# A change to a kernel

A Trainium2 kernel in raw Bass. Each change is traced through the code before it is run; then its result is given, and at the end why.

## The inputs

The reference program's inputs, by name, type and shape:

~~~text
L0_attn_x: float32 [4, 1024, 256]
L0_attn_norm1_w: float32 [256]
L0_attn_Wx: float32 [256, 256]
L0_attn_Wy: float32 [256, 256]
L0_attn_conv_w: float32 [4, 256]
L0_attn_conv_b: float32 [256]
L0_attn_Wi: float32 [256, 256]
L0_attn_Wa: float32 [256, 256]
L0_attn_lam: float32 [256]
L0_attn_Wo: float32 [256, 256]
L0_attn_norm2_w: float32 [256]
L0_attn_Wg: float32 [256, 1024]
L0_attn_Wu: float32 [256, 1024]
L0_attn_Wd: float32 [1024, 256]
L0_ffn_W1: float32 [256, 1024]
L0_ffn_b1: float32 [1024]
L0_ffn_W2: float32 [1024, 256]
L0_ffn_b2: float32 [256]
~~~

## The kernel

This version passes the check below. Parts that the changes do not touch are left out, as marked.

~~~python
from contextlib import ExitStack
import concourse.bass as bass
from concourse import mybir
FP32 = mybir.dt.float32
FP32R = mybir.dt.float32r
ACT = mybir.ActivationFunctionType
ALU = mybir.AluOpType
P = 128
T = 512
TT = T // P
TAPS = 4
LOOKBACK = TAPS - 1
# ... lines 13 to 16 left out
SLOTS = 2
LAG_UP = 10
LAG_DOWN = 11
DMA = 16
def griffin_mlp_kernel(nc, x, norm1_w, Wx, Wy, conv_w, conv_b, Wi, Wa, lam, Wo, norm2_w, Wg, Wu, Wd,
                       W1, b1, W2, b2, out):
    B, S, D = x.shape
    H = Wg.shape[1]
    KD = D // P
    KH = H // P
    PAIRS = TT // 2
# ... lines 28 to 33 left out
    with ctx:
        def sb(name, shape, dt=FP32):
            return ctx.enter_context(nc.sbuf_tensor(name, shape, dt))
        def sem(name):
            return ctx.enter_context(nc.semaphore(name))
# ... lines 39 to 45 left out
        with nc.sbuf_tensor("first_tT", [P, 2, KD, T], FP32) as raw:
            first_tT = [raw[:, c, :, :] for c in range(2)]
        with nc.sbuf_tensor("raw_2", [P, WIDTH], FP32) as raw:
# ... lines 49 to 53 left out
        with nc.sbuf_tensor("raw_xyai", [P, 4, KD * D], FP32) as raw:
# ... lines 55 to 60 left out
        xs = [sb(f"xs{i}", [P, TT, D]) for i in range(2)]
        h1 = [sb("h1_0", [P, TT, D])]
        with nc.sbuf_tensor("raw_o", [P, KD * D], FP32) as raw:
            raw_of["o"] = raw[:, :]
        h1.append(sb("h1_1", [P, TT, D]))
        with nc.sbuf_tensor("raw_1", [P, WIDTH], FP32) as raw:
            raw_of["1"] = raw[:, :]
        rows = [sb(f"row{i}", [P, TT, D]) for i in range(2)]
        normed = sb("normed", [P, TT, D])
        xb = sb("xb", [P, KD, T])
# ... lines 71 to 74 left out
        with nc.sbuf_tensor("raw_gud", [P, 3, WIDTH], FP32) as raw:
# ... lines 76 to 83 left out
        VECS = {"n1": 0, "cb": 2, "lam": 4, "n2": 6, "cw": 8, "b1": 16}
        NV = 16 + KH
        vec_rows = sb("vec_rows", [NV, P])
        vecs = sb("vecs", [P, NV])
# ... lines 88 to 91 left out
        sp = sb("sp", [P, 5, KD])
        ss1 = sb("ss1", [P, TT])
        ss2 = sb("ss2", [P, TT])
        rstd1 = sb("rstd1", [P, TT])
# ... lines 96 to 99 left out
        xv = sb("xv", [P, KD, LOOKBACK + T])
        xtail = sb("xtail", [P, KD, LOOKBACK])
        h_last = sb("h_last", [P, KD])
        psum = [ctx.enter_context(nc.psum_tensor(f"psum{i}", [P, T], FP32)) for i in range(8)]
        GATE, UP, DOWN, SECOND, MIX = 0, 1, 2, 4, 6
        def vec(name, m):
            return vecs[:, VECS[name] + m:VECS[name] + m + 1]
# ... lines 107 to 112 left out
        def pair_of(tile, q):
            return tile[:, 2 * q:2 * q + 2, :].rearrange("p t d -> p (t d)")
        def gate_bank(r):
            return psum[SECOND] if r in (1, 3, 5) else psum[GATE]
        def up_bank(r):
            return psum[SECOND + 1] if r in (1, 3, 5) else psum[UP]
        def x_squares(c):
# ... lines 120 to 125 stand in the diff
            return psum[bank + q][:, :].rearrange("p (f t) -> p f t", f=KD)
        def taps_done(c, step, m):
            return m * LOOKBACK + step + 1 if c == 0 else 6 * c + step * KD + m + 1
        LAST = CHUNKS - 1
        STEPS = 2 * KH
        def step_cols(i):
            return slice((i // SLOTS) % 2 * (T // 2), ((i // SLOTS) % 2 + 1) * (T // 2))
        def step_bank(i):
            return psum[(GATE, UP, MIX, MIX + 1)[i % 4]][:, 0:T // 2]
        def last_sum(tt):
            return psum[SECOND][:, 0:D] if tt == TT - 1 else psum[DOWN + tt // 2][:, (tt % 2) * D:(tt % 2 + 1) * D]
        vecs_loaded = sem("vecs_loaded")
        b2_loaded = sem("b2_loaded")
        w_loaded = {n: sem(f"w_{n}_loaded") for n in dram}
# ... lines 140 to 145 left out
        vecs_ready = sem("vecs_ready")
        lam_step = sem("lam_step")
        lam_abs = sem("lam_abs")
        lam_exp = sem("lam_exp")
        x_loaded = [sem(f"x_loaded{i}") for i in range(2)]
        x0_loaded = [sem(f"x0_loaded{q}") for q in range(PAIRS)]
        out_stored = [sem(f"out_stored{i}") for i in range(2)]
        x_squared = sem("x_squared")
        rms1_ms = sem("rms1_ms")
        rms1_rstd = sem("rms1_rstd")
# ... lines 156 to 161 stand in the diff
        xhead_ready = sem("xhead_ready")
        xraw_ready = sem("xraw_ready")
        xtail_saved = sem("xtail_saved")
        tap_done = sem("tap_done")
        taps_added = sem("taps_added")
        xb_hi_ready = sem("xb_hi_ready")
        xb_lo_ready = sem("xb_lo_ready")
        wa_done = sem("wa_done")
        wi_done = sem("wi_done")
# ... lines 171 to 182 left out
        hy_ready = sem("hy_ready")
# ... lines 184 to 189 left out
        rms2_rstd = sem("rms2_rstd")
# ... lines 191 to 227 left out
        def _(sync):
# ... lines 229 to 240 left out
            def store_out(c):
                for q in range(PAIRS):
                    sync.wait_ge(out_ready, 4 * c + 2 * q + 2)
                    at = c * PAIRS + q
# ... lines 245 to 270 left out
            for tiles in (slice(0, 2), slice(2, 3), slice(3, 4)):
                sync.wait_ge(out_ready, TT * LAST + tiles.stop)
                at = LAST * PAIRS + tiles.start // 2
                cols = slice(tiles.start % 2, (tiles.stop - 1) % 2 + 1)
# ... lines 275 to 279 left out
        def _(pe):
            def product_step(dst, n, m, k, hi, lo):
                cols = slice(m * P, (m + 1) * P)
# ... lines 283 to 285 left out
            def product(dst, n, m, hi, lo):
                for k in range(KD):
                    last = product_step(dst, n, m, k, hi, lo)
# ... lines 289 to 293 left out
            def transposed(src, done, bank=MIX):
                for f in range(KD):
                    for tt in range(TT):
                        last = nc.tensor.transpose(psum[bank + f][:, tt * P:(tt + 1) * P],
                                                   src[:, tt, f * P:(f + 1) * P], ident[:, :])
                    last.then_inc(done, 1)
            def transposed_by_pairs(src, c, ready, done, bank, fillers):
                for q in range(PAIRS):
                    pe.wait_ge(ready, 4 * c + 2 * q + 2)
                    for tt in (2 * q, 2 * q + 1):
                        for f in range(KD):
                            last = nc.tensor.transpose(pair_bank(bank, q)[:, f, (tt % 2) * P:(tt % 2 + 1) * P],
                                                       src[:, tt, f * P:(f + 1) * P], ident[:, :])
                    last.then_inc(done, 1)
                    keep_running(fillers[q], SECOND)
            def half_bank(bank, tt):
                return psum[bank + tt // 2][:, (tt % 2) * D:(tt % 2 + 1) * D]
            def toks(tt):
                return slice(tt * P, (tt + 1) * P)
# ... lines 313 to 316 left out
            def transpose_t(c):
                pe.wait_ge(uT_lo_ready, 2 * c)
                pe.wait_ge(t_ready, 4 * c + 4)
                transposed(normed, tT_done)
            def raw_weight(n):
                return raw_of[n].rearrange("p (k n) -> p k n", k=KD)
            def raw_step(dst, n, m, k, moving):
                return nc.tensor.matmul(dst, raw_weight(n)[:, k, m * P:(m + 1) * P], moving[:, k, :], start=(k == 0),
                                        stop=(k == KD - 1))
            def raw_product(bank, n, moving, done):
                for m in range(KD):
# ... lines 328 to 343 stand in the diff
                        if q == 0:
                            pe.wait_ge(hy_ready, k + 1)
                        for tt in (2 * q, 2 * q + 1):
                            last = nc.tensor.matmul(half_bank(bank, tt), gy[:, k, toks(tt)], raw_weight("o")[:, k, :],
                                                    start=k == 0 and tt % 2 == 0, stop=k == KD - 1,
                                                    skip_group_check=True)
                    last.then_inc(wo_done, 1)
            def mix_x(c, ms=range(KD)):
                pe.wait_ge(tT_lo_ready, 2 * (c - 2) + 2)
                for m in ms:
                    if c == 2:
                        pe.wait_ge(h1_ready, 2 * (c - 1) + m + 1)
                    product(psum[MIX + m][:, :], "x", m, tT_hi, tT_lo).then_inc(wx_done, 1)
            def mix_decay(c, bank=MIX):
# ... lines 358 to 360 left out
                for m in range(KD):
                    product(psum[bank + m][:, :], "a", m, mT_hi, mT_lo).then_inc(wa_done, 1)
            def mix_input(c, bank=MIX):
                for m in range(KD):
                    if bank == MIX:
                        pe.wait_ge(tanh_a_ready, 2 * c + m + 1)
                    product(psum[bank + m][:, :], "i", m, mT_hi, mT_lo).then_inc(wi_done, 1)
            def mix_y(c, bank=MIX):
                for m in range(KD):
                    if bank == MIX:
                        pe.wait_ge(tanh_i_ready, 2 * c + m + 1)
                    product(psum[bank + m][:, :], "y", m, tT_hi, tT_lo).then_inc(wy_done, 1)
            def mix_out(c, bank=MIX):
                pe.wait_ge(hy_lo_ready, 2 * (c - 1) + 2)
                for tt in range(TT):
                    for k in range(KD):
                        last = product_by_tokens(half_bank(bank, tt), "o", k, mT_hi[:, k, toks(tt)],
# ... lines 378 to 408 left out
            def down(r):
# ... lines 410 to 415 left out
                for tt in range(TT):
                    last = product_by_tokens(half_bank(DOWN, tt), "d", m, gu_hi[:, r % SLOTS, toks(tt)],
# ... lines 418 to 421 left out
            def step_up(i):
# ... lines 423 to 431 left out
                cols = slice(m * P, (m + 1) * P)
                for k in range(KD):
# ... lines 434 to 437 left out
                    last = nc.tensor.matmul(step_bank(i), w_lo["1"][:, k, cols], x1T_hi[:, k, half(q)], start=False,
# ... lines 439 to 455 left out
            def last_second():
# ... lines 457 to 478 left out
                for tt in (2, 3):
                    for i in (STEPS - 2, STEPS - 1):
                        pe.wait_ge(step_lo_ready, i + 1)
                        last = step_tile(i, tt)
# ... lines 483 to 497 left out
            def mlp_down(w):
# ... lines 499 to 502 left out
                for tt in range(TT):
                    last = product_by_tokens(half_bank(SECOND, tt), "2", m, hid_hi[:, w % SLOTS, toks(tt)],
# ... lines 505 to 563 left out
                if mixing and m == 5 and p >= 1:
                    mix_out(n)
            def keep_running(times, bank):
                for _ in range(times):
                    nc.tensor.matmul(psum[bank][:, 0:P], ident[:, :], ident[:, :], start=True, stop=True)
            pe.wait_ge(ident_ready, 1)
            keep_running(8, SECOND)
# ... lines 571 to 591 stand in the diff
            pe.wait_ge(gy_ready, KD)
            raw_product(DOWN, "y", first_tT[1], wy_done)
            transposed_by_pairs(normed, 0, u_ready, uT_done, GATE, (0, 5))
            for r in range(KH):
                first_period(r)
            for r in range(KH, UNITS):
                round_of(r)
# ... lines 599 to 601 left out
        def _(act):
            def square_first_x():
                for q in range(PAIRS):
                    act.wait_ge(x0_loaded[q], DMA)
                    for tt in (2 * q, 2 * q + 1):
                        last = nc.scalar.activation(flat(decay)[:, tt * D:(tt + 1) * D], xs[0][:, tt, :], ACT.Square,
                                                    accum_out=ss1[:, tt:tt + 1])
                    last.then_inc(x_squared, 1)
            def square_x(c):
                act.wait_ge(x_loaded[c % 2], (c // 2 + c % 2) * DMA)
# ... lines 612 to 614 left out
                for tt in range(TT):
                    last = nc.scalar.activation(flat(decay)[:, tt * D:(tt + 1) * D], xs[c % 2][:, tt, :], ACT.Square,
                                                accum_out=ss1[:, tt:tt + 1])
                last.then_inc(x_squared, 1)
            def third_norm_t():
                act.wait_ge(uT_done, 2)
                act.wait_ge(rms1_rstd, x_squares(2))
                for tt in range(TT):
                    nc.scalar.activation(normed[:, tt, :], xs[0][:, tt, :], ACT.Copy,
                                         scale=rstd1[:, tt:tt + 1]).then_inc(t_ready, 1)
            def split_hi(dst, done, ready, c, bank=MIX):
                for f in range(KD):
                    act.wait_ge(done, 2 * c + f + 1)
                    nc.scalar.activation(dst[:, f, :], psum[bank + f][:, :], ACT.Copy).then_inc(ready, 1)
            def split_hi_by_pairs(dst, c, bank, done, ready):
# ... lines 630 to 639 stand in the diff
                                     scale=vec("cw", LOOKBACK * KD + m)).then_inc(tap_done, 1)
            def xb_hi(c, ms=range(KD)):
                for m in ms:
                    act.wait_ge(taps_added, taps_done(c, LOOKBACK - 1, m))
                    nc.scalar.activation(mT_hi[:, m, :], xb[:, m, :], ACT.Copy).then_inc(xb_hi_ready, 1)
            def tanh_decay(c, bank=MIX):
                act.wait_ge(x_squared, x_squares(2 if c == 1 else max(c, 1)))
                for m in range(KD):
                    act.wait_ge(wa_done, 2 * c + m + 1)
                    nc.scalar.activation(decay[:, m, :], psum[bank + m][:, :], ACT.Tanh,
                                         scale=0.5).then_inc(tanh_a_ready, 1)
            def tanh_input(c, bank=MIX):
                if c >= 1:
                    act.wait_ge(h1_squared, h1_squares(c - 1))
                for m in range(KD):
                    act.wait_ge(wi_done, 2 * c + m + 1)
                    nc.scalar.activation(inp[:, m, :], psum[bank + m][:, :], ACT.Tanh,
                                         scale=0.5).then_inc(tanh_i_ready, 1)
            def exp_decay(c):
                for m in range(KD):
                    act.wait_ge(tanh_a_ready, 2 * c + m + 1)
# ... lines 661 to 667 stand in the diff
            def gate_scale(c):
                for m in range(KD):
                    act.wait_ge(gate_room, 2 * c + m + 1)
                    nc.scalar.activation(xv[:, m, 0:T], xv[:, m, 0:T], ACT.Sqrt,
                                         scale=-0.25).then_inc(gate_ready, 1)
            def hy_hi(c):
                for m in range(KD):
                    act.wait_ge(hy_ready, 2 * c + m + 1)
                    nc.scalar.activation(mT_hi[:, m, :], gy[:, m, :], ACT.Copy).then_inc(hy_hi_ready, 1)
            def gelu_y(c, bank=MIX):
                if c == 1:
                    act.wait_ge(wo_done, PAIRS)
                elif c >= 2:
                    act.wait_ge(hy_lo_ready, 2 * (c - 1))
                for m in range(KD):
                    act.wait_ge(wy_done, 2 * c + m + 1)
                    nc.scalar.activation(gy[:, m, :], psum[bank + m][:, :],
                                         ACT.Gelu_apprx_tanh).then_inc(gy_ready, 1)
            def square_h1(c):
                act.wait_ge(rms2_ms, h1_squares(c - 1))
                for tt in range(TT):
                    act.wait_ge(h1_ready, 2 * c + tt // 2 + 1)
                    last = nc.scalar.activation(flat(inp)[:, tt * D:(tt + 1) * D], h1[c % 2][:, tt, :], ACT.Square,
                                                accum_out=ss2[:, tt:tt + 1])
                last.then_inc(h1_squared, 1)
            def square_first_h1(c):
                if c:
                    act.wait_ge(rms2_ms, h1_squares(c - 1))
                for q in range(PAIRS):
                    act.wait_ge(h1_ready, 2 * c + q + 1)
                    for tt in (2 * q, 2 * q + 1):
                        last = nc.scalar.activation(flat(inp)[:, tt * D:(tt + 1) * D], h1[c][:, tt, :], ACT.Square,
                                                    accum_out=ss2[:, tt:tt + 1])
                    last.then_inc(h1_squared, 1)
            def first_norm_u(c):
                act.wait_ge(tT_done, 4 + 2 * c)
                for q in range(PAIRS):
                    act.wait_ge(rms2_rstd, 2 * c + q + 1)
                    for tt in (2 * q, 2 * q + 1):
                        nc.scalar.activation(normed[:, tt, :], h1[c][:, tt, :], ACT.Copy,
                                             scale=rstd2[:, tt:tt + 1]).then_inc(u_ready, 1)
# ... lines 709 to 714 left out
            def relu(w):
# ... lines 716 to 720 left out
                nc.scalar.activation(hid_raw[:, w % SLOTS, :], bank[:, :], ACT.Relu,
                                     bias=vec("b1", m)).then_inc(relu_ready, 1)
                if w >= SLOTS:
                    act.wait_ge(e_done, w - SLOTS + 1)
                nc.scalar.activation(hid_hi[:, w % SLOTS, :], bank[:, :], ACT.Relu,
                                     bias=vec("b1", m)).then_inc(hid_hi_ready, 1)
            def step_relu(i):
# ... lines 728 to 732 left out
                nc.scalar.activation(hid_raw[:, i % SLOTS, step_cols(i)], step_bank(i), ACT.Relu,
                                     bias=vec("b1", i % KH)).then_inc(step_relu_ready, 1)
# ... lines 735 to 738 left out
                nc.scalar.activation(hid_hi[:, i % SLOTS, step_cols(i)], step_bank(i), ACT.Relu,
                                     bias=vec("b1", i % KH)).then_inc(step_hi_ready, 1)
            def weight_hi(n, norm=None, ks=None):
                act.wait_ge(w_loaded[n], DMA)
                for k in range(pieces[n]) if ks is None else ks:
                    dst, src = piece(flat(w_hi[n]), n, k), piece(raw_of[n], n, k)
                    if norm:
                        ins = nc.scalar.activation(dst, src, ACT.Copy, scale=vec(norm, k))
                    else:
                        ins = nc.scalar.activation(dst, src, ACT.Copy)
                    ins.then_inc(hi_split[n], 1)
            def units(r):
                return 0 <= r < UNITS
            def first_period(r):
# ... lines 753 to 763 stand in the diff
                    xb_hi(n, [1])
                if r == 2:
                    weight_hi("x", "n1")
                    weight_hi("y", "n1")
                    weight_hi("d", ks=[1])
                if r == 3:
                    weight_hi("2", ks=[1])
# ... lines 771 to 790 left out
            def round_of(r):
# ... lines 792 to 821 left out
                if mixing:
                    if m == 0:
                        conv_start(n, 0)
# ... lines 825 to 830 left out
            act.wait_ge(vecs_transposed, 1)
            nc.scalar.activation(vecs[:, :], psum[UP][:, 0:NV], ACT.Copy).then_inc(vecs_ready, 1)
            act.wait_ge(vecs_ready, 1)
            nc.scalar.activation(sp[:, 0, :], vecs[:, VECS["lam"]:VECS["lam"] + KD], ACT.Abs).then_inc(lam_abs, 1)
            act.wait_ge(lam_abs, 1)
            nc.scalar.activation(sp[:, 1, :], sp[:, 0, :], ACT.Exp, scale=-1.0).then_inc(lam_exp, 1)
            act.wait_ge(tT_done, 1)
# ... lines 838 to 862 stand in the diff
            for r in range(KH, UNITS):
                round_of(r)
            for w in (UNITS - KH - 2, UNITS - KH - 1):
                relu(w)
            for q in range(PAIRS):
                act.wait_ge(x1T_done, 2 * LAST + q + 1)
                nc.scalar.activation(x1T_hi[:, :, half(q)], pair_bank(MIX, q), ACT.Copy).then_inc(x1T_hi_ready, 1)
# ... lines 870 to 872 left out
        def _(dve):
            def split_lo(dst, hi, hi_ready, ready, c, bank=MIX):
                for f in range(KD):
                    dve.wait_ge(hi_ready, 2 * c + f + 1)
                    nc.vector.tensor_tensor(dst[:, f, :], psum[bank + f][:, :], hi[:, f, :].bitcast(FP32),
                                            ALU.subtract).then_inc(ready, 1)
            def split_lo_by_pairs(dst, hi, c, bank, hi_ready, ready):
                for q in range(PAIRS):
# ... lines 881 to 899 stand in the diff
                    dve.wait_ge(xhead_ready, c + 1)
                    dve.wait_ge(xraw_ready, 2 * c + m + 1)
                    dve.wait_ge(tap_done, 2 * c + m + 1)
                else:
                    dve.wait_ge(taps_added, taps_done(c, step - 1, m))
                nc.vector.scalar_tensor_tensor(
                    xb[:, m, :], xv[:, m, tap:tap + T], vec("cw", tap * KD + m), xb[:, m, :],
                    ALU.mult, ALU.add).then_inc(taps_added, 1)
            def convolve(c, step):
                for m in range(KD):
                    convolve_half(c, step, m)
            def xb_lo(c, ms=range(KD)):
                for m in ms:
                    dve.wait_ge(xb_hi_ready, 2 * (c - 1) + m + 1)
                    nc.vector.tensor_tensor(mT_lo[:, m, :], xb[:, m, :], mT_hi[:, m, :].bitcast(FP32),
                                            ALU.subtract).then_inc(xb_lo_ready, 1)
            def room(c, ms=range(KD)):
                for m in ms:
                    dve.wait_ge(a_squared, 2 * c + m + 1)
                    nc.vector.tensor_scalar(xv[:, m, 0:T], xv[:, m, 0:T], 1.0, -GATE_FLOOR, ALU.subtract,
                                            ALU.min).then_inc(gate_room, 1)
            def gated_input(c, ms=range(KD)):
                for m in ms:
                    dve.wait_ge(tanh_i_ready, 2 * c + m + 1)
                    nc.vector.scalar_tensor_tensor(inp[:, m, :], inp[:, m, :], 1.0, xb[:, m, :], ALU.add,
                                                   ALU.mult).then_inc(ix_ready, 1)
            def scan_input(c, m):
                dve.wait_ge(gate_ready, 2 * c + m + 1)
                dve.wait_ge(ix_ready, 2 * c + m + 1)
                nc.vector.tensor_tensor(inp[:, m, :], inp[:, m, :], xv[:, m, 0:T], ALU.mult).then_inc(b_ready, 1)
# ... lines 930 to 949 left out
            def add_mix(c, q, bank=MIX):
                dve.wait_ge(wo_done, 2 * c + q + 1)
                nc.vector.tensor_tensor(pair_of(h1[c % 2], q), psum[bank + q][:, :], pair_of(xs[c % 2], q),
                                        ALU.add).then_inc(h1_ready, 1)
            def statistics(c, i, q, sum_ready):
# ... lines 955 to 960 left out
                for tt in (2 * q, 2 * q + 1):
                    dve.wait_ge(bn_done[i], 4 * c + tt + 1)
                    last = nc.vector.bn_aggr(ln_mv[i][:, tt, :], ln_stats[i][:, tt, :])
# ... lines 964 to 1003 left out
            def last_tile_sum(tt):
                total = rows[LAST % 2][:, tt, :]
                dve.wait_ge(tile_e_done, tt - 1)
                nc.vector.tensor_tensor(total, last_sum(tt), total, ALU.add).then_inc(s2_ready, 1)
# ... lines 1008 to 1011 left out
            def last_tile_norm(tt):
                total = rows[LAST % 2][:, tt, :]
                dve.wait_ge(ln_rstd_ready[1], 2 * LAST + tt)
                nc.vector.tensor_scalar(total, total, ln_mv[1][:, tt, 0:1], ln_rstd[1][:, tt:tt + 1],
                                        ALU.subtract, ALU.mult).then_inc(out_ready, 1)
            def weight_lo(n, norm=None, ks=None):
                for k in range(pieces[n]) if ks is None else ks:
                    dve.wait_ge(hi_split[n], k + 1)
                    dst, src = piece(flat(w_lo[n]), n, k), piece(raw_of[n], n, k)
                    hi = piece(flat(w_hi[n]), n, k).bitcast(FP32)
                    if norm:
                        ins = nc.vector.scalar_tensor_tensor(dst, src, vec(norm, k), hi, ALU.mult, ALU.subtract)
                    else:
                        ins = nc.vector.tensor_tensor(dst, src, hi, ALU.subtract)
                    ins.then_inc(lo_split[n], 1)
# ... lines 1027 to 1030 left out
                    scan_input(c, k)
                for k in range(KD):
                    scan(c, k)
            def first_period(r):
                n = 1
                if r == 4:
                    gated_input(n)
# ... lines 1038 to 1046 stand in the diff
                    weight_lo("y", "n1")
                if r == 5:
                    gated(n, [0])
                if r == 6:
                    hy_lo(n)
                if r == 7:
# ... lines 1053 to 1061 stand in the diff
                    weight_lo("x", "n1")
                if r == 3:
                    weight_lo("1")
                    weight_lo("2")
                    weight_lo("d", ks=[1])
                    weight_lo("o")
                if r == 4:
# ... lines 1069 to 1074 left out
                if r == 7:
                    add_mix(n, 1)
                    split_lo(tT_lo, tT_hi, tT_hi_ready, tT_lo_ready, 0, bank=SECOND)
                    first_sum(0)
                    statistics(0, 0, 0, s1_ready)
                    split_lo_by_pairs(uT_lo, uT_hi, 1, SECOND, uT_hi_ready, uT_lo_ready)
                    statistics(0, 0, 1, s1_ready)
            def round_of(r):
# ... lines 1083 to 1124 left out
                if mixing:
                    if r == KH:
                        convolve_half(n, 0, 1)
                    if r == KH + 1:
                        convolve_half(n, 1, 1)
                        convolve(n, 2)
                    if m == 1 and p >= 2:
                        convolve(n, 1)
                        convolve(n, 2)
# ... lines 1134 to 1140 left out
                    statistics(s, 1, 1, s2_ready)
                if units(r - LAG_UP):
                    hidden_lo(r - LAG_UP)
            steps = 0
            def lam_stepped(ins):
                nonlocal steps
# ... lines 1147 to 1198 stand in the diff
                round_of(r)
            dve.wait_ge(d_done, UNITS)
            dve.wait_ge(xh_ready, 2 * CHUNKS)
            dve.wait_ge(out_stored[LAST % 2], LAST // 2 * PAIRS * DMA)
            for q in range(PAIRS):
                nc.vector.tensor_tensor(pair_of(rows[LAST % 2], q), psum[DOWN + q][:, :], pair_of(h1[LAST % 2], q),
                                        ALU.add).then_inc(s1_ready, 1)
# ... lines 1206 to 1210 left out
            for q in range(PAIRS):
                dve.wait_ge(x1T_hi_ready, 2 * LAST + q + 1)
                nc.vector.tensor_tensor(x1T_lo[:, :, half(q)], pair_bank(MIX, q),
                                        x1T_hi[:, :, half(q)].bitcast(FP32), ALU.subtract).then_inc(x1T_lo_ready, 1)
            for i in range(STEPS):
# ... lines 1216 to 1222 left out
                if i == 10:
# ... lines 1224 to 1226 left out
                    nc.vector.tensor_tensor(total, psum[DOWN][:, :], total, ALU.add).then_inc(s2_ready, 1)
# ... lines 1228 to 1236 left out
        def _(pool):
            def first_rms(c, ss, squared, ms_done, rstd, rstd_ready):
                for q in range(PAIRS):
                    tiles = slice(2 * q, 2 * q + 2)
                    pool.wait_ge(squared, 2 * c + q + 1)
                    nc.gpsimd.tensor_scalar(rstd[:, tiles], ss[:, tiles], 1.0 / D, RMS_EPS, ALU.mult,
                                            ALU.add).then_inc(ms_done, 1)
# ... lines 1244 to 1246 left out
            def rms(count, ss, squared, ms_done, rstd, rstd_ready):
                pool.wait_ge(squared, count)
                nc.gpsimd.tensor_scalar(rstd[:, :], ss[:, :], 1.0 / D, RMS_EPS, ALU.mult,
                                        ALU.add).then_inc(ms_done, 1)
                pool.wait_ge(ms_done, count)
                nc.gpsimd.tensor_tensor(rstd[:, :], rstd[:, :], minus_half[:, :], ALU.pow).then_inc(rstd_ready, 1)
            def norm_t(c):
                if c == 1:
                    pool.wait_ge(tT_done, 2)
                elif c >= 2:
                    pool.wait_ge(uT_done, 2 * c)
                pool.wait_ge(rms1_rstd, x_squares(c))
                for tt in range(TT):
                    nc.gpsimd.tensor_scalar(normed[:, tt, :], xs[c % 2][:, tt, :], rstd1[:, tt:tt + 1], 0.0,
                                            ALU.mult, ALU.add).then_inc(t_ready, 1)
            def head(c):
                if c >= 1:
                    pool.wait_ge(hy_ready, 2 * c)
# ... lines 1265 to 1271 stand in the diff
                pool.wait_ge(xraw_ready, 2 * c + 2)
                nc.gpsimd.tensor_copy(xtail[:, :, :], xv[:, :, T:T + LOOKBACK]).then_inc(xtail_saved, 1)
            def norm_u(c):
                rms(h1_squares(c), ss2, h1_squared, rms2_ms, rstd2, rms2_rstd)
                pool.wait_ge(tT_done, 2 * c + 2)
                pool.wait_ge(rms2_rstd, h1_squares(c))
                for tt in range(TT):
                    nc.gpsimd.tensor_scalar(normed[:, tt, :], h1[c % 2][:, tt, :], rstd2[:, tt:tt + 1], 0.0,
                                            ALU.mult, ALU.add).then_inc(u_ready, 1)
            def add_x_h1(c):
                pool.wait_ge(u_ready, 4 * c + 4)
                for q in range(PAIRS):
                    total = pair_of(h1[c % 2], q)
                    nc.gpsimd.tensor_tensor(total, total, pair_of(xs[c % 2], q), ALU.add).then_inc(xh_ready, 1)
            def ln_scale(c, i, q):
                pool.wait_ge(mv_done[i], 2 * c + q + 1)
                pair_rstd = ln_rstd[i][:, 2 * q:2 * q + 2]
                nc.gpsimd.tensor_scalar(pair_rstd, ln_mv[i][:, 2 * q:2 * q + 2, 1], 1.0, LN_EPS, ALU.mult,
                                        ALU.add).then_inc(ve_done[i], 1)
# ... lines 1291 to 1293 left out
            def add_b2(c):
                row = rows[c % 2]
                pool.wait_ge(x1T_done, 2 * c + 2)
                for tt in range(TT):
                    nc.gpsimd.tensor_tensor(row[:, tt, :], row[:, tt, :], b2_rows[:, :],
                                            ALU.add).then_inc(b2_added, 1)
# ... lines 1300 to 1305 left out
            def round_of(r):
# ... lines 1307 to 1330 left out
                if m == 3 and second:
                    for q in range(PAIRS):
# ... lines 1333 to 1335 left out
                if mixing:
                    if m == 6:
                        norm_u(n)
                        if n + 1 < CHUNKS:
                            rms(x_squares(n + 1), ss1, x_squared, rms1_ms, rstd1, rms1_rstd)
# ... lines 1341 to 1344 left out
            nc.gpsimd.memset(ident[:, :], 0.0).then_inc(ident_zero, 1)
            nc.gpsimd.memset(minus_half[:, :], -0.5)
            pool.wait_ge(ident_zero, 1)
            nc.gpsimd.affine_select(out=ident[:, :], in_=ident[:, :], compare_op=ALU.not_equal, fill=1.0,
                                    base=0, pattern=[[-1, P]], channel_multiplier=1).then_inc(ident_ready, 1)
            head(0)
            first_rms(0, ss1, x_squared, rms1_ms, rstd1, rms1_rstd)
# ... lines 1352 to 1358 stand in the diff
            tail(1)
            pool.wait_ge(b2_loaded, DMA)
            for r in range(UNITS):
                round_of(r)
            for q in range(PAIRS):
                ln_scale(LAST, 0, q)
            add_b2(LAST)
            for q in range(PAIRS):
                ln_scale(LAST - 1, 1, q)
            ln_scale(LAST, 1, 0)
            for tt in (2, 3):
                pool.wait_ge(mv_done[1], 2 * LAST + tt)
                tile_rstd = ln_rstd[1][:, tt:tt + 1]
                nc.gpsimd.tensor_scalar(tile_rstd, ln_mv[1][:, tt:tt + 1, 1], 1.0, LN_EPS, ALU.mult,
                                        ALU.add).then_inc(ve_done[1], 1)
# ... lines 1374 to 1398 left out
~~~

## The check

Each version is built for the chip and then run in the instruction-level simulator with its race detector on. The run must end, and the outputs must be finite and agree with the reference within bounds. A version can fail by a data race, a semaphore race, a deadlock, NaN or inf, wrong values, a read of memory that it has not written, or a refusal by the build. The simulator fills memory that was never written with NaN and refuses most reads of bytes that still belong to an earlier tile.

## Change 1, to the kernel above

~~~diff
--- before.py
+++ after.py
@@ -120,6 +120,11 @@
             return c + 2
         def h1_squares(c):
             return c + 2 + min(c, 1)
+        def first_span(h):
+            return slice(h * (T // 2 - LOOKBACK), (h + 1) * (T // 2))
+        def first_x_bank(m, h, reach=0):
+            at = h * LOOKBACK - reach
+            return psum[2 * m + h][:, at:at + T // 2]
         def half(q):
             return slice(q * (T // 2), (q + 1) * (T // 2))
         def pair_bank(bank, q):
@@ -156,6 +161,9 @@
         t_ready = sem("t_ready")
         tT_done = sem("tT_done")
         first_tT_ready = sem("first_tT_ready")
+        half_wx_done = sem("half_wx_done")
+        half_base_ready = sem("half_base_ready")
+        half_taps_added = sem("half_taps_added")
         tT_hi_ready = sem("tT_hi_ready")
         tT_lo_ready = sem("tT_lo_ready")
         wx_done = sem("wx_done")
@@ -328,16 +336,38 @@
                     for k in range(KD):
                         last = raw_step(psum[bank + m][:, :], n, m, k, moving)
                     last.then_inc(done, 1)
-            def first_x(c):
-                pe.wait_ge(first_tT_ready, 4 + 2 * c)
-                raw_product(MIX, "x", first_tT[c], wx_done)
-            def first_decay(bank):
-                for k in range(KD):
-                    pe.wait_ge(taps_added, taps_done(0, LOOKBACK - 1, k))
+            def first_x():
+                for m in range(KD):
+                    for h in range(2):
+                        pe.wait_ge(first_tT_ready, 2 * h + 2)
+                        if m == 0 and h == 1:
+                            pe.wait_ge(vecs_ready, 1)
+                        cols = first_span(h)
+                        for k in range(KD):
+                            last = nc.tensor.matmul(psum[2 * m + h][:, 0:cols.stop - cols.start],
+                                                    raw_weight("x")[:, k, m * P:(m + 1) * P],
+                                                    first_tT[0][:, k, cols], start=(k == 0), stop=(k == KD - 1))
+                        last.then_inc(half_wx_done if h == 0 else wx_done, 1)
+            def second_x():
+                pe.wait_ge(first_tT_ready, 6)
+                raw_product(MIX, "x", first_tT[1], wx_done)
+            def first_gates():
+                def decay_step(k):
                     for m in range(KD):
-                        last = raw_step(psum[bank + m][:, :], "a", m, k, xb)
+                        last = raw_step(psum[GATE + m][:, :], "a", m, k, xb)
                         if k == KD - 1:
                             last.then_inc(wa_done, 1)
+                pe.wait_ge(w_loaded["a"], DMA)
+                pe.wait_ge(taps_added, taps_done(0, LOOKBACK - 1, 0))
+                decay_step(0)
+                pe.wait_ge(w_loaded["i"], DMA)
+                raw_step(psum[SECOND][:, :], "i", 0, 0, xb)
+                pe.wait_ge(taps_added, taps_done(0, LOOKBACK - 1, 1))
+                decay_step(1)
+                raw_step(psum[SECOND][:, :], "i", 0, 1, xb).then_inc(wi_done, 1)
+                for k in range(KD):
+                    last = raw_step(psum[SECOND + 1][:, :], "i", 1, k, xb)
+                last.then_inc(wi_done, 1)
             def first_out(bank):
                 for q in range(PAIRS):
                     for k in range(KD):
@@ -571,21 +601,15 @@
             pe.wait_ge(vecs_loaded, 6 * DMA)
             nc.tensor.transpose(psum[UP][:, 0:NV], vec_rows[:, :], ident[0:NV, 0:NV]).then_inc(vecs_transposed, 1)
             keep_running(1, SECOND)
-            transposed_by_pairs(normed, 0, t_ready, tT_done, MIX, (2, 3))
+            transposed_by_pairs(normed, 0, t_ready, tT_done, MIX, (2, 0))
             pe.wait_ge(w_loaded["x"], DMA)
-            first_x(0)
-            keep_running(7, SECOND)
-            pe.wait_ge(vecs_ready, 1)
-            pe.wait_ge(w_loaded["a"], DMA)
-            first_decay(GATE)
-            pe.wait_ge(w_loaded["i"], DMA)
-            raw_product(SECOND, "i", xb, wi_done)
-            pe.wait_ge(tap_done, 2)
+            first_x()
+            first_gates()
             pe.wait_ge(t_ready, 8)
             transposed(normed, tT_done)
             pe.wait_ge(w_loaded["y"], DMA)
             raw_product(DOWN, "y", first_tT[0], wy_done)
-            first_x(1)
+            second_x()
             pe.wait_ge(w_loaded["o"], DMA)
             pe.wait_ge(tanh_i_ready, KD)
             first_out(SECOND)
@@ -630,10 +654,17 @@
                 for q in range(PAIRS):
                     act.wait_ge(done, 2 * c + q + 1)
                     nc.scalar.activation(dst[:, :, half(q)], pair_bank(bank, q), ACT.Copy).then_inc(ready, 1)
+            def first_conv_start(m, h):
+                act.wait_ge(half_wx_done if h == 0 else wx_done, m + 1)
+                nc.scalar.activation(xb[:, m, half(h)], first_x_bank(m, h), ACT.Identity, bias=vec("cb", m),
+                                     scale=vec("cw", LOOKBACK * KD + m)
+                                     ).then_inc(half_base_ready if h == 0 else tap_done, 1)
+                if h == 1:
+                    nc.scalar.activation(xtail[:, m, :], psum[2 * m + h][:, T // 2:T // 2 + LOOKBACK],
+                                         ACT.Copy).then_inc(xraw_ready, 1)
             def conv_start(c, m):
                 act.wait_ge(wx_done, 2 * c + m + 1)
-                if c >= 1:
-                    act.wait_ge(hy_ready, 2 * c)
+                act.wait_ge(hy_ready, 2 * c)
                 nc.scalar.activation(xv[:, m, LOOKBACK:LOOKBACK + T], psum[MIX + m][:, :],
                                      ACT.Copy).then_inc(xraw_ready, 1)
                 nc.scalar.activation(xb[:, m, :], psum[MIX + m][:, :], ACT.Identity, bias=vec("cb", m),
@@ -661,7 +692,7 @@
                     nc.scalar.activation(decay[:, m, :], decay[:, m, :], ACT.Exp, bias=half_c[:, m:m + 1],
                                          scale=half_c[:, m:m + 1]).then_inc(a_ready, 1)
             def square_decay(c):
-                act.wait_ge(xtail_saved, c + 1)
+                act.wait_ge(xtail_saved, c)
                 for m in range(KD):
                     act.wait_ge(a_ready, 2 * c + m + 1)
                     nc.scalar.activation(xv[:, m, 0:T], decay[:, m, :], ACT.Square).then_inc(a_squared, 1)
@@ -753,11 +784,12 @@
                 n = 1
                 gelu_gate(r)
                 if r == 0:
+                    weight_hi("d", ks=[0])
+                    conv_start(n, 1)
+                if r == 1:
                     weight_hi("a")
                     weight_hi("i")
-                    weight_hi("1", ks=[0])
-                if r == 1:
-                    weight_hi("1", ks=[1])
+                    weight_hi("1")
                     weight_hi("o")
                     xb_hi(n, [0])
                     weight_hi("2", ks=[0])
@@ -838,25 +870,27 @@
             for f in range(KD):
                 nc.scalar.activation(first_tT[0][:, f, half(0)], pair_bank(MIX, 0)[:, f, :], ACT.Copy,
                                      scale=vec("n1", f)).then_inc(first_tT_ready, 1)
-            conv_start(0, 0)
-            conv_start(0, 1)
+            for m in range(KD):
+                for h in range(2):
+                    first_conv_start(m, h)
             square_x(1)
-            weight_hi("g", "n2")
             tanh_decay(0, bank=GATE)
             act.wait_ge(consts_ready, 1)
             exp_decay(0)
             tanh_input(0, bank=SECOND)
             gate_scale(0)
+            act.wait_ge(tT_done, 4)
+            nc.scalar.activation(first_tT[1][:, 1, :], psum[MIX + 1][:, :], ACT.Copy,
+                                 scale=vec("n1", 1)).then_inc(first_tT_ready, 1)
             act.preload_act_table(ACT.Gelu_apprx_tanh)
             gelu_y(0, bank=DOWN)
+            weight_hi("g", "n2")
             weight_hi("u", "n2")
-            conv_start(1, 0)
-            conv_start(1, 1)
             square_first_h1(0)
             first_norm_u(0)
             split_hi_by_pairs(uT_hi, 0, GATE, uT_done, uT_hi_ready)
+            conv_start(1, 0)
             gelu_y(1, bank=DOWN)
-            weight_hi("d", ks=[0])
             act.wait_ge(lo_split["g"], pieces["g"])
             for r in range(KH):
                 first_period(r)
@@ -881,19 +915,31 @@
                     dve.wait_ge(hi_ready, 2 * c + q + 1)
                     nc.vector.tensor_tensor(dst[:, :, half(q)], pair_bank(bank, q), hi[:, :, half(q)].bitcast(FP32),
                                             ALU.subtract).then_inc(ready, 1)
-            def first_norm_t():
-                for q in range(PAIRS):
-                    dve.wait_ge(rms1_rstd, q + 1)
-                    for tt in (2 * q, 2 * q + 1):
-                        nc.vector.tensor_scalar(normed[:, tt, :], xs[0][:, tt, :], rstd1[:, tt:tt + 1], None,
-                                                ALU.mult).then_inc(t_ready, 1)
+            def first_norm_t(q):
+                dve.wait_ge(rms1_rstd, q + 1)
+                for tt in (2 * q, 2 * q + 1):
+                    nc.vector.tensor_scalar(normed[:, tt, :], xs[0][:, tt, :], rstd1[:, tt:tt + 1], None,
+                                            ALU.mult).then_inc(t_ready, 1)
             def squared_decay():
-                dve.wait_ge(xtail_saved, 1)
                 for m in range(KD):
                     dve.wait_ge(a_ready, m + 1)
                     nc.vector.tensor_tensor(xv[:, m, 0:T], decay[:, m, :], decay[:, m, :],
                                             ALU.mult).then_inc(a_squared, 1)
                     room(0, [m])
+            def first_convolve(m, h):
+                ready, base = (half_taps_added, half_base_ready) if h == 0 else (taps_added, tap_done)
+                dve.wait_ge(base, m + 1)
+                if h == 1:
+                    dve.wait_ge(xraw_ready, m + 1)
+                for step in range(LOOKBACK):
+                    reach = step + 1
+                    tap = LOOKBACK - reach
+                    if step:
+                        dve.wait_ge(ready, m * LOOKBACK + step)
+                    out = xb[:, m, reach:T // 2] if h == 0 else xb[:, m, half(1)]
+                    src = psum[2 * m][:, 0:T // 2 - reach] if h == 0 else first_x_bank(m, 1, reach)
+                    nc.vector.scalar_tensor_tensor(out, src, vec("cw", tap * KD + m), out, ALU.mult,
+                                                   ALU.add).then_inc(ready, 1)
             def convolve_half(c, step, m):
                 tap = LOOKBACK - 1 - step
                 if step == 0:
@@ -1038,9 +1084,9 @@
                     room(n)
                 gate_times_up(r)
                 if r == 0:
+                    weight_lo("d", ks=[0])
+                if r == 1:
                     convolve_half(n, 1, 0)
-                if r == 1:
-                    convolve_half(n, 2, 0)
                 if r == 2:
                     weight_lo("a")
                 if r == 3:
@@ -1053,9 +1099,10 @@
                     add_mix(n, 0)
                 gate_lo(r)
                 if r == 0:
+                    convolve_half(n, 0, 1)
+                if r == 1:
                     convolve_half(n, 1, 1)
-                if r == 1:
-                    convolve_half(n, 2, 1)
+                    convolve(n, 2)
                     xb_lo(n)
                 if r == 2:
                     weight_lo("i")
@@ -1147,52 +1194,50 @@
                 steps += 1
                 ins.then_inc(lam_step, 1)
                 dve.wait_ge(lam_step, steps)
-            first_norm_t()
+            lams = vecs[:, VECS["lam"]:VECS["lam"] + KD]
+            e, z, s, poly = (sp[:, i, :] for i in (1, 2, 3, 4))
+            def series(odds):
+                for odd in odds:
+                    lam_stepped(nc.vector.scalar_tensor_tensor(poly, poly, 1.0 / odd, z, ALU.add, ALU.mult))
+            first_norm_t(0)
+            dve.wait_ge(lam_exp, 1)
+            lam_stepped(nc.vector.tensor_scalar(z, e, 2.0, None, ALU.add))
+            lam_stepped(nc.vector.reciprocal(s, z))
+            first_norm_t(1)
+            lam_stepped(nc.vector.tensor_tensor(s, s, e, ALU.mult))
+            lam_stepped(nc.vector.tensor_tensor(z, s, s, ALU.mult))
+            lam_stepped(nc.vector.tensor_scalar(poly, z, 1.0 / 17.0, None, ALU.mult))
+            series((15,))
             dve.wait_ge(vecs_ready, 1)
             dve.wait_ge(tT_done, 2)
             for f in range(KD):
                 nc.vector.tensor_scalar(first_tT[0][:, f, half(1)], pair_bank(MIX, 1)[:, f, :], vec("n1", f), None,
                                         ALU.mult).then_inc(first_tT_ready, 1)
-            lams = vecs[:, VECS["lam"]:VECS["lam"] + KD]
-            e, z, s, poly = (sp[:, i, :] for i in (1, 2, 3, 4))
-            dve.wait_ge(lam_exp, 1)
-            lam_stepped(nc.vector.tensor_scalar(z, e, 2.0, None, ALU.add))
-            lam_stepped(nc.vector.reciprocal(s, z))
-            lam_stepped(nc.vector.tensor_tensor(s, s, e, ALU.mult))
-            lam_stepped(nc.vector.tensor_tensor(z, s, s, ALU.mult))
-            lam_stepped(nc.vector.tensor_scalar(poly, z, 1.0 / 17.0, None, ALU.mult))
-            for odd in range(15, 5, -2):
-                lam_stepped(nc.vector.scalar_tensor_tensor(poly, poly, 1.0 / odd, z, ALU.add, ALU.mult))
             for m in range(KD):
-                for step in range(LOOKBACK):
-                    convolve_half(0, step, m)
-            for odd in range(5, 1, -2):
-                lam_stepped(nc.vector.scalar_tensor_tensor(poly, poly, 1.0 / odd, z, ALU.add, ALU.mult))
+                for h in range(2):
+                    first_convolve(m, h)
+            series(range(13, 1, -2))
             lam_stepped(nc.vector.scalar_tensor_tensor(poly, poly, 1.0, s, ALU.add, ALU.mult))
             lam_stepped(nc.vector.tensor_scalar(z, lams, 0.0, -0.5 * C_CONST, ALU.max, ALU.mult))
             nc.vector.scalar_tensor_tensor(half_c[:, :], poly, -C_CONST, z, ALU.mult,
                                            ALU.add).then_inc(consts_ready, 1)
-            weight_lo("g", "n2", ks=[0])
             squared_decay()
-            gated_input(0, [0])
+            for k in range(KD):
+                gated_input(0, [k])
             dve.wait_ge(tT_done, 4)
-            for f in range(KD):
-                nc.vector.tensor_scalar(first_tT[1][:, f, :], psum[MIX + f][:, :], vec("n1", f), None,
-                                        ALU.mult).then_inc(first_tT_ready, 1)
-            gated_input(0, [1])
+            nc.vector.tensor_scalar(first_tT[1][:, 0, :], psum[MIX][:, :], vec("n1", 0), None,
+                                    ALU.mult).then_inc(first_tT_ready, 1)
             scan_both(0)
             gated(0)
+            weight_lo("g", "n2", ks=[0])
+            add_mix(0, 0, bank=SECOND)
             weight_lo("g", "n2", ks=[1])
-            add_mix(0, 0, bank=SECOND)
-            convolve_half(1, 0, 0)
             add_mix(0, 1, bank=SECOND)
-            dve.wait_ge(rms2_rstd, 1)
-            convolve_half(1, 0, 1)
             dve.wait_ge(rms2_rstd, 2)
             weight_lo("u", "n2", ks=[0])
             split_lo_by_pairs(uT_lo, uT_hi, 0, GATE, uT_hi_ready, uT_lo_ready)
             weight_lo("u", "n2", ks=[1])
-            weight_lo("d", ks=[0])
+            convolve_half(1, 0, 0)
             for r in range(KH):
                 first_period(r)
             for r in range(KH, UNITS):
@@ -1265,7 +1310,10 @@
                 if c % 2 == 0:
                     nc.gpsimd.memset(xv[:, :, 0:LOOKBACK], 0.0).then_inc(xhead_ready, 1)
                 else:
-                    pool.wait_ge(xtail_saved, c)
+                    if c == 1:
+                        pool.wait_ge(xraw_ready, 2)
+                    else:
+                        pool.wait_ge(xtail_saved, c - 1)
                     nc.gpsimd.tensor_copy(xv[:, :, 0:LOOKBACK], xtail[:, :, :]).then_inc(xhead_ready, 1)
             def tail(c):
                 pool.wait_ge(xhead_ready, c + 1)
@@ -1352,7 +1400,6 @@
             pool.wait_ge(t_ready, 4)
             rms(x_squares(1), ss1, x_squared, rms1_ms, rstd1, rms1_rstd)
             norm_t(1)
-            tail(0)
             head(1)
             first_rms(0, ss2, h1_squared, rms2_ms, rstd2, rms2_rstd)
             add_x_h1(0)
~~~

### Trace

1. The diff, in order.
 - Helpers: `first_span` gives x columns; `first_x_bank` gives bank `2*m + h`.
 - Semaphores: `half_wx_done`, `half_base_ready`, `half_taps_added` are new.
 - PE: `first_x`, `second_x` and `first_gates` replace `first_x(c)`, `first_decay` and the input product. Banks 0 to 3 hold the x halves, 0 and 1 the decay gate, 4 and 5 the input gate. Fillers and the `tap_done` wait go.
 - ACT: `first_conv_start` writes `xb` halves and `xtail`. `conv_start` always waits `hy_ready`. `square_decay` waits `xtail_saved` at `c`. Weight splits and `conv_start(1, m)` move. ACT now writes `first_tT[1][:, 1]`.
 - DVE: `first_norm_t(q)` is split, `first_convolve` reads PSUM, the softplus series is interleaved, DVE writes only `first_tT[1][:, 0]`, and chunk 1's convolution moves.
 - Pool: `head(1)` waits `xraw_ready` 2, later odd heads wait `c - 1`, and `tail(0)` is gone.

2. Shapes. T = 512 and LOOKBACK = 3. `first_span(0)` is 0:256 and `first_span(1)` is 253:512, which is 259 columns. Half 1 at reach 0 reads 3:259, at reach 3 reads 0:256. Position 3 holds token 256, so reach r reads r tokens earlier. Half 0 at reach r writes `xb[reach:256]` from `0:256 - reach`. `xtail` copies 256:259, tokens 509 to 511. All reads lie in written columns, and 259 fp32 fit one bank. The convolution op has one PSUM tensor input, which the Trainium skill's PSUM page allows for VectorE.

3. Do the x banks collide with older tenants? Bank 1 held the vector transpose; `pe.wait_ge(vecs_ready, 1)` precedes m = 0, h = 1. Bank 4 is filler only. The gate products reuse banks 0 and 1 after `taps_added` 3, which is m = 0, half 1, step 2. That DVE chain waited `tap_done` 1 and `xraw_ready` 1, so ACT's reads of bank 1 are over. DVE's half 0 chain is earlier on a FIFO queue. Banks 2 and 3 are rewritten by the y product after `taps_added` 6. These close.

4. Who fills `first_tT[0]` before PE reads it? The new line is `pe.wait_ge(first_tT_ready, 2 * h + 2)`: 2 for h = 0 and 4 for h = 1. Increments: ACT, after `act.wait_ge(tT_done, 1)`, writes `first_tT[0][:, f, half(0)]` for f = 0, 1, adding 2. DVE, after `vecs_ready` 1 and `tT_done` 2, writes `half(1)` for f = 0, 1, adding 2.
 For 4, every one of these is needed, because the later two increments follow `tT_done` 4, which PE reaches only after `first_x`. For 2, ACT's two, DVE's two, or one of each suffice, unless DVE's are ordered after ACT's.

5. Is there such an order? DVE's inputs before its first `half(1)` write are `rms1_rstd` 1 and 2, `lam_exp` 1, `vecs_ready` 1, its own `lam_step`, and `tT_done` 2.
 - `vecs_ready` and `lam_exp` are ACT increments issued before ACT waits on `tT_done` 1.
 - `rms1_rstd` needs `x_squared`, and is needed for `t_ready`, which is needed for `tT_done` 1 and 2; it cannot depend on ACT's later copies.
 - `tT_done` 2 comes from PE in `transposed_by_pairs(normed, 0, t_ready, tT_done, MIX, (2, 0))`. Between the pairs PE waits only `t_ready` 4, which DVE itself gives, and runs fillers.
 No wait in this path consumes ACT's `first_tT_ready` increments. The two writers are therefore unordered, though ACT will usually be first. `pe.wait_ge(w_loaded["x"], DMA)` says nothing about either.

6. Consequence. The wait at value 2 may be satisfied by DVE's two increments while ACT's half 0 copies are pending; PE would then read `first_tT[0][:, k, 0:256]` unordered with ACT's write. The old code waited for 4, where the mix did not matter. So different increments can meet this wait, on the first trip of `first_x`, m = 0, h = 0.

7. Second shared use: `second_x` waits 6. ACT adds one for f = 1 and DVE one for f = 0, both after `tT_done` 4. All six are needed, so it closes.

8. Half 1's wait for 4 in turn: no fifth increment precedes it, as step 4 showed. For m = 1, h = 0, the wait for 2 follows the wait for 4 on the same queue, so only the very first one is ambiguous.

9. `xv` without `tail(0)`. Does `squared_decay` race Pool's memset of `xv[:, :, 0:LOOKBACK]`? `head(0)` precedes `first_rms` on Pool, and DVE waits `rms1_rstd`. The skill's GPSIMD page says an instruction completes when all eight cores are done and each core takes its own shares in turn, so the memset is over. `head(1)` waits `hy_ready` 2 and `xraw_ready` 2, so `xtail` is written before it is copied and chunk 0's scratch use of `xv` is done. Counts: `tail(1)` gives `xtail_saved` 1, which `square_decay(1)` awaits; `head(3)` waits 2, given by `tail(2)`. These agree.

10. Convolution counts in chunk 1: `taps_done(1, step, m)` is 7 + 2*step + m. DVE issues (0,0) = 7, (0,1) = 8 at r = 0, (1,0) = 9, (1,1) = 10, then 11 and 12 at r = 1. The order holds. `half_taps_added` runs 1 to 6 with waits `m * 3 + step`; `taps_added` does likewise.

11. Deadlock? ACT at r = 1 waits taps 11 and 12, and DVE's (2,0) now follows `gate_lo(1)`. The old (2,1) also followed `gate_lo(1)`, with ACT's `xb_hi(n, [1])` in the same r = 1 block, so any ACT result that `gate_lo(1)` needs must already come before that point; from `xb_hi(n, [0])` to there ACT issues only that copy, which DVE awaits in `xb_lo(n)` after `gate_lo(1)`, and `weight_hi("2", ks=[0])`, whose `weight_lo` comes at r = 3, so the new 11 adds no new cycle beyond the old 12. ACT's `gelu_gate` body is left out. `conv_start(1, 1)` at r = 0 feeds DVE's (0,1) at r = 0 after `gate_lo(0)`; ACT waits there only for `wx_done` 4 and `hy_ready` 2, both earlier.

12. Other prologue waits: ACT's `gate_scale(0)` needs `room`, which DVE issues within `squared_decay` before `gated_input`; then both copy `first_tT[1]` after `tT_done` 4. PE reaches that after `first_gates` and `t_ready` 8, needing neither. No cycle shows.

13. Weighing. Arithmetic, banks and the remaining counts hold in the printed lines. The one fault is the wait for `first_tT_ready` 2, which ACT's and DVE's unordered increments can both meet. The ambiguous wait itself is met before the PE read that it guards, so the semaphore race ranks ahead of the data race that follows from it. The forecast is a semaphore race on `first_tT_ready`.

Verdict before the run: it fails with a semaphore race (chance of passing: 7 in 100).

### Result

The version failed with a semaphore race.

~~~text
SemaphoreRace: DVE (I-5337) increments semaphore 151:first_tT_ready from 2 to 3 and is not ordered after PE (I-149)'s wait for it >= 2, which can be met by Activation (I-4160) (incremented it to 1), Activation (I-4161) (incremented it to 2) and also by Activation (I-4160) (incremented it to 1) and this update: on hardware the wait may pass after either.
~~~

## Trying a fix

Steps 5 and 6 found this: PE (I-149) waits for `first_tT_ready` 2, counted from Activation (I-4160, I-4161), while DVE (I-5337) is unordered. A DVE wait for `KD` before its `half(1)` writes orders them and keeps PE's early start; no other printed wait slips likewise.

~~~diff
--- before.py
+++ after.py
@@ -1210,4 +1210,5 @@
             series((15,))
             dve.wait_ge(vecs_ready, 1)
+            dve.wait_ge(first_tT_ready, KD)
             dve.wait_ge(tT_done, 2)
             for f in range(KD):
~~~

DVE's increments to 3 and 4 now come after both of ACT's, so only ACT's can meet the wait for 2. The last two follow `tT_done` 4, hence PE's wait for 4. No cycle arises: ACT's copies need `tT_done` 1, for which DVE has already issued `first_norm_t(0)`. The remaining risk is a second fault in the moved chunk 1 work or in left-out lines. Chance of passing: 86 in 100.

The patched version passed the check.

The pass confirms the cause: with `dve.wait_ge(first_tT_ready, KD)` only ACT's two updates can meet PE's first wait. The patch cures the fault and keeps PE's early start; the patched version was not run on a chip. It gives up the overlap of DVE's `half(1)` copies with ACT's `half(0)` copies. One semaphore for each half, raised by one engine and awaited by PE to `KD`, would keep that overlap.

## Why change 1 failed

For a wait for at least a count, an increment that was not counted is safe when it is ordered after the wait or after the increments that the wait counted. The message applies this rule, and DVE's first update had neither order. The passing kernel's `pe.wait_ge(first_tT_ready, 4 + 2 * c)` waited for 4 at c = 0, which needs all four updates.

A chip could be harmed: the Trainium skill's architecture page says that engines run in parallel and synchronise only through semaphores, so PE could read `first_tT[0][:, 1, 0:256]` before ACT writes it (not run).

The trace in hindsight. The forecast was right, and for the real cause. Steps 4 and 5 decided it and hold: the wait for 2 can be met by one update of each engine, and no wait orders DVE's after ACT's. Step 7 holds for `second_x`'s wait for 6, and step 8 for the repeated wait for 2 at m = 1, so only the first trip is ambiguous.

Step 11 rests partly on left-out gate bodies. The patched version leaves the `xtail`, bank and tap order unchanged, so its pass settles those doubts, for the simulator only.

To carry over. When a wait on a semaphore raised by two engines is lowered from the full count to a part of it, check whether any mixture of their unordered increments reaches the lower value; if one does, give each part its own semaphore, or order the second engine's increments after those of the first that the wait counts, or after the wait itself.
